# A change to a kernel

A Trainium2 kernel in raw Bass. Each change is traced through the code before it is run; then its result is given, and at the end why.

## The inputs

The reference program's inputs, by name, type and shape:

~~~text
x: float32 [16, 256, 2048]
ctx_1024: float32 [16, 256, 512]
g_xattn: float32 [1]
g_ffn: float32 [1]
L0_xattn_Wq: float32 [256, 256]
L0_xattn_Wk: float32 [256, 256]
L0_xattn_Wv: float32 [256, 256]
L0_xattn_Wskip: float32 [256, 256]
L0_ffn_lora_A: float32 [8, 16, 2048]
L0_ffn_lora_B: float32 [8, 2048, 16]
L0_ffn_W: float32 [2048, 2048]
L0_ffn_bias: float32 [2048]
L0_ffn_lora_weights: float32 [8]
~~~

## The kernel

This version passes the check below. Parts that the changes do not touch are left out, as marked.

~~~python
from contextlib import ExitStack
import concourse.bass as bass
from concourse import mybir
F32 = mybir.dt.float32
F16 = mybir.dt.float16
U32 = mybir.dt.uint32
ALU = mybir.AluOpType
ACT = mybir.ActivationFunctionType
AX = mybir.AxisListType
RMAX = bass.bass_isa.ReduceOp.max
P = 128
EXPONENT = 0x7F800000
TINY = 1e-30
EPS = 1e-5
U_EXP = 10
P_EXP = 14
IN_EXP = 6
GV_EXP = -7
W_EXP = 14
LORA_SCALE = 2.0
def flamingo_kernel(nc, x, ctx_in, g_xattn, g_ffn, wq, wk, wv, wskip, lora_a, lora_b, w, bias,
                    lora_weights, out):
    B, C, N = x.shape
    M = ctx_in.shape[2]
    NADAPT, RANK, D = lora_a.shape
    O = w.shape[0]
    CT = C // P
    MT = M // P
    CH = 512
    NQ = N // CH
    TPC = CH // P
    TPB = N // P
    KT = D // P
    OC = O // CH
    ST = B * C // P
    XPB = CT * NQ
    assert CT == 2 and MT == 4 and NQ == 4 and TPC == 4 and NADAPT * RANK == P
    x1_dram = nc.dram_tensor("x1_scratch", [B, C, N], F32, kind="Internal").ap()
# ... lines 39 to 43 left out
    with ExitStack() as outer:
        def sem(name):
            return outer.enter_context(nc.semaphore(name))
        def keep(name, shape, dt):
            return outer.enter_context(nc.sbuf_tensor(name, shape, dt))
        ident = keep("ident", [P, P], F32)
        xring = keep("xring", [P, 4, D], F32)
        u2 = keep("u2", [P, D], F32)
        bt = keep("bt", [P, O], F32)
        biasg = keep("biasg", [P, O], F32)
        tg = keep("tg", [P, 2], F32)
        coef = keep("coef", [P, 1], F32)
        wabs = keep("wabs", [P, O * D // (P * 1024)], F32)
        minus_half = keep("minus_half", [P, 2], F32)
        idle_pool = keep("idle_pool", [P, 1], F32)
        idle_dve = keep("idle_dve", [P, 1], F32)
        a_nat = xring[:, 1, :]
        w_stage = [xring[:, 2 + i, :].rearrange("p (t d) -> p t d", t=4) for i in range(2)]
        b_nat = u2[:, :].rearrange("p (t n r) -> p t n r", n=NADAPT, r=RANK)
        s_ident0 = sem("s_ident0")
        s_ident = sem("s_ident")
        s_lora_in = sem("s_lora_in")
        s_wstage = [sem("s_wstage0"), sem("s_wstage1")]
        def load_w_block(eng, blk):
            oc, db = blk // 4, blk % 4
            src = w[oc * CH:(oc + 1) * CH, db * 512:(db + 1) * 512].rearrange("(t p) d -> p t d", p=P)
            eng.dma_start(w_stage[blk % 2], src).then_inc(s_wstage[blk % 2], 16)
        with ExitStack() as phase:
            def sb(name, shape, dt):
                return phase.enter_context(nc.sbuf_tensor(name, shape, dt))
            def ps(name):
                return phase.enter_context(nc.psum_tensor(name, [P, CH], F32))
# ... lines 76 to 107 left out
            cscale = sb("cscale", [P, 1], F32)
            e_scale = sb("e_scale", [P, 2], F32)
            a_att = sb("a_att", [P, 2], F32)
            nmax = sb("nmax", [P, 4], F32)
            nbias = sb("nbias", [P, 4], F32)
            rsum = sb("rsum", [P, 4], F32)
            rinv = sb("rinv", [P, 4], F32)
# ... lines 115 to 141 left out
            s_scanned = sem("s_scanned")
# ... lines 143 to 153 left out
            s_ctxl = sem("s_ctxl")
            s_gvh = sem("s_gvh")
            s_gv = sem("s_gv")
            s_energy = sem("s_energy")
            s_nmax = sem("s_nmax")
            s_nbias = sem("s_nbias")
            s_exp = sem("s_exp")
# ... lines 161 to 167 left out
            s_gv_ps = sem("s_gv_ps")
# ... lines 169 to 173 left out
            SCANS = O * D // (P * 1024)
            SPB = SCANS // B
            assert SPB == 2
            w_pieces = w.rearrange("o (h d) -> (o h) d", d=1024).rearrange("(n p) d -> n p d", p=P)
            LAG = 7
            def piece(b, par, s, first):
                if first and s < LAG:
                    return None
                q, rest = divmod(s - LAG if s >= LAG else s - LAG + TPB, 2 * CT)
                return (b, par, q, rest // 2, rest % 2) if s >= LAG else (b - 1, 1 - par, q, rest // 2, rest % 2)
            GV = {9: 0, 10: 1, 11: 2, 12: 3}
            def batches(emit, eng):
                emit(0, 0, True, False)
                with eng.Fori(0, (B - 2) // 2) as i:
                    emit(2 * i + 1, 1, False, False)
                    emit(2 * i + 2, 0, False, False)
                emit(B - 1, (B - 1) % 2, False, True)
            with nc.Block() as block:
                @block.sync
                def _(sp):
# ... lines 194 to 197 left out
                    def load_x(b, par, q):
                        sp.dma_start(xb[:, par, :, q * CH:(q + 1) * CH], x_rows[b, :, :, q * CH:(q + 1) * CH]
                                     ).then_inc(s_x_in[par][q], 16)
# ... lines 201 to 209 left out
                        load_x(0, 0, q)
                    sp.dma_start(biasg[:, :], bias.rearrange("(a n) -> a n", a=1).to_broadcast([P, O])
                                 ).then_inc(s_bias_in, 16)
                    sp.dma_start(a_nat, lora_a.rearrange("n r d -> (n r) d")).then_inc(s_lora_in, 16)
                    for n in range(NADAPT):
                        sp.dma_start(coef[n * RANK:(n + 1) * RANK, :],
                                     lora_weights[n:n + 1].rearrange("(a n) -> a n", a=1).to_broadcast([RANK, 1])
                                     ).then_inc(s_lora_in, 16)
                    load_w_block(sp, 0)
                    load_w_block(sp, 1)
                    for n in range(NADAPT):
                        sp.dma_start(b_nat[:, :, n, :], lora_b[n].rearrange("(p t) r -> p t r", p=P)
                                     ).then_inc(s_lora_in, 16)
                    def emit(b, par, first, last):
                        if not last:
                            sp.wait_ge(s_ctxl, b + 1)
# ... lines 226 to 231 left out
                                if not first:
                                    sp.wait_ge(s_x1_stored[q], 16 * CT * b)
                                load_x(b + 1, 1 - par, q)
                        for q in range(2):
                            for ct in range(CT):
                                store_x1(b, par, q, ct, XPB * b + CT * q + ct)
                    batches(emit, sp)
# ... lines 239 to 254 left out
                    def u_low(b, q):
                        for ct in range(CT):
                            pool.wait_ge(s_uh, 8 * b + 2 * q + ct + 1)
                            cols = slice(q * CH, (q + 1) * CH)
                            nc.gpsimd.tensor_tensor(ul[:, ct, cols], u32[:, ct, :], uh[:, ct, cols],
                                                    ALU.subtract).then_inc(s_ul, 1)
# ... lines 261 to 274 left out
                    def emit(b, par, first, last):
                        if not last:
                            ctx_max(b + 1)
                        u_low(b, 2)
                        u_low(b, 3)
                        if not last:
                            rstd_of(b + 1, 1 - par)
                            u_low(b + 1, 0)
                            u_low(b + 1, 1)
                    batches(emit, pool)
                @block.scalar
                def _(act):
                    act.wait_ge(s_gates_in, 32)
                    nc.scalar.activation(tg[:, :], gates[:, :], ACT.Tanh).then_inc(s_tanh, 1)
                    def ctx_high(b):
                        act.wait_ge(s_csc, 4 * b + 4)
# ... lines 291 to 369 left out
                def _(dve):
# ... lines 371 to 385 left out
                    def normalise(b, par, q):
                        if q == 0:
                            dve.wait_ge(s_rstd, b + 1)
                            dve.wait_ge(s_mean, b + 1)
                        for ct in range(CT):
                            n = 8 * b + 2 * q + ct
                            if not (isinstance(n, int) and n < 2):
                                dve.wait_ge(s_ul, n - 1)
                            nc.vector.tensor_scalar(u32[:, ct, :], xb[:, par, ct, q * CH:(q + 1) * CH],
                                                    mean[:, par, ct:ct + 1], rstd[:, par, ct:ct + 1],
                                                    ALU.subtract, ALU.mult).then_inc(s_u32, 1)
# ... lines 397 to 425 left out
                    def gv_low(b, par, k):
                        dve.wait_ge(s_gvh, 4 * b + k + 1)
                        dst, hi = (gl[:, par, k, :], gh[:, par, k, :]) if k < 2 else \
                            (vl[:, par, 2 * k - 4:2 * k - 2, :].rearrange("p t c -> p (t c)"),
                             vh[:, par, 2 * k - 4:2 * k - 2, :].rearrange("p t c -> p (t c)"))
                        nc.vector.scalar_tensor_tensor(out=dst, in0=ps_gv[k][:, :], scalar=2.0 ** GV_EXP, in1=hi,
                                                       op0=ALU.mult, op1=ALU.subtract).then_inc(s_gv, 1)
# ... lines 433 to 442 left out
                    def row_sum(j, s):
                        dve.wait_ge(s_exp, j + 1)
                        nc.vector.reciprocal(rinv[:, s % 4:s % 4 + 1], rsum[:, s % 4:s % 4 + 1]).then_inc(s_rinv, 1)
# ... lines 446 to 508 left out
                    def emit(b, par, first, last):
                        for s in range(TPB):
                            j = TPB * b + s
                            if not last and s - 1 in GV:
                                gv_low(b + 1, 1 - par, GV[s - 1])
                            row_max(b, par, s)
                            if not (first and s < 1):
                                row_sum(j - 1, (s - 1) % TPB)
# ... lines 517 to 541 left out
                                    normalise(b + 1, 1 - par, 0)
                                if s == 14:
                                    normalise(b + 1, 1 - par, 1)
                    STATS = {3: 0, 6: 1, 9: 2, 11: 3}
                    batches(emit, dve)
                    row_sum(TPB * B - 1, TPB - 1)
                    for s in (TPB - 3, TPB - 2, TPB - 1):
                        p_low(TPB * (B - 1) + s, s)
                    add_piece(piece(B - 1, (B - 1) % 2, TPB - 1, False))
                    for s in range(LAG):
                        add_piece(piece(B, B % 2, s, False))
                @block.tensor
                def _(pe):
                    def split_product(dst, terms, finish):
                        ops = [(lo_l if k == 2 else hi_l, lo_r if k == 1 else hi_r)
# ... lines 557 to 605 left out
                    def transpose_p(j, s):
                        pe.wait_ge(s_pn, j + 1)
                        if not (isinstance(j, int) and j < 2):
                            pe.wait_ge(s_ptl, j - 1)
                        for mt in range(MT):
                            ins = nc.tensor.transpose(ps_t[s % 2][:, mt * P:(mt + 1) * P],
                                                      pf[:, s % 4, mt * P:(mt + 1) * P], ident[:, :])
                        ins.then_inc(s_t, 1)
                    def sum_piece(what, first, last):
                        b, par, q, ct, is_att = what
                        n = XPB * b + CT * q + ct
                        cols = slice(q * CH, (q + 1) * CH)
                        rows = slice(ct * P, (ct + 1) * P)
                        k = 2 * ct + is_att
                        if q == 0 and first:
                            pe.wait_ge(s_gv, k + 1)
                        elif q == 1 and not last:
                            pe.wait_ge(s_gv, 4 * (b + 1) + k + 1)
                        else:
                            pe.wait_ge(s_x1 if is_att else s_skip_add, n - 1)
                        if not is_att:
                            split_product(ps_s[ct][:, :],
# ... lines 628 to 637 left out
                    def emit(b, par, first, last):
                        for s in range(TPB):
                            energy(b, par, s, first)
                            if not last and s in GV:
                                k = GV[s]
                                pe.wait_ge(s_x1 if k % 2 else s_skip_add, XPB * b + k // 2 + 1)
                                g_or_v(b + 1, 1 - par, k)
                            if piece(b, par, s, first):
                                sum_piece(piece(b, par, s, first), first, last)
                            if not (first and s < 2):
                                transpose_p(TPB * b + s - 2, (s - 2) % TPB)
                    batches(emit, pe)
                    for s in range(LAG):
                        sum_piece(piece(B, B % 2, s, False), False, False)
                        if s < 2:
                            transpose_p(TPB * B + s - 2, TPB + s - 2)
        with ExitStack() as phase:
            def sb(name, shape, dt):
                return phase.enter_context(nc.sbuf_tensor(name, shape, dt))
            def ps(name):
                return phase.enter_context(nc.psum_tensor(name, [P, CH], F32))
            wh = sb("wh", [P, OC * KT, CH], F16)
            wl = sb("wl", [P, OC * KT, CH], F16)
            u2h = sb("u2h", [P, 2, KT, P], F16)
            u2l = sb("u2l", [P, 2, KT, P], F16)
            fmax = sb("fmax", [P, 3], F32)
            fmaxa = sb("fmaxa", [P, 3], F32)
            fbound = sb("fbound", [P, 2], F32)
            fpow = sb("fpow", [P, 1], F32)
            frec = sb("frec", [P, 1], F32)
            fscale = sb("fscale", [P, 1], F32)
            a_ffn = sb("a_ffn", [P, 1], F32)
            stats2 = sb("stats2", [P, 4, 6], F32)
            mv2 = sb("mv2", [P, 2], F32)
            vare2 = sb("vare2", [P, 1], F32)
            rstd2 = sb("rstd2", [P, 1], F32)
            ps_w = [ps(f"ps_w{i}") for i in range(4)]
            ps_u = [ps("ps_u0"), ps("ps_u1")]
            ps_f = [ps("ps_f0"), ps("ps_f1")]
            s_bt_ps = sem("s_bt_ps")
            s_bt = sem("s_bt")
            s_fmax = sem("s_fmax")
            s_fmaxa = sem("s_fmaxa")
            s_fsc = sem("s_fsc")
            s_unit = sem("s_unit")
            s_wh = sem("s_wh")
            s_wl = sem("s_wl")
# ... lines 685 to 694 left out
            s_u2l = sem("s_u2l")
            s_f = sem("s_f")
            s_out = sem("s_out")
            def row_tiles(emit, eng):
                for r in range(4):
                    emit(r, 0, r, r == 0, False)
                with eng.Fori(1, ST // 4 - 1) as i:
                    for r in range(4):
                        emit(4 * i + r, i, r, False, False)
                for r in range(4):
                    emit(ST - 4 + r, ST // 4 - 1, r, False, r == 3)
            with nc.Block() as block:
                @block.sync
                def _(sp):
                    def load_row(i, r):
                        sp.dma_start(xring[:, r, :], x1_tiles[i, :, :]).then_inc(s_row_in[r], 16)
                    load_row(0, 0)
                    for blk in range(2, 16):
                        sp.wait_ge(s_unit, 4 * (blk - 1))
                        load_w_block(sp, blk)
                    sp.wait_ge(s_unit, OC * KT)
                    load_row(1, 1)
                    load_row(2, 2)
# ... lines 718 to 730 left out
                    row_tiles(emit, sp)
                    sp.wait_ge(s_out_stored, 16 * (ST - 1 + OC))
                @block.gpsimd
                def _(pool):
                    pool.wait_ge(s_fmax, 3)
                    nc.gpsimd.partition_all_reduce(fmaxa[:, :], fmax[:, :], P, RMAX).then_inc(s_fmaxa, 1)
                    def prepare(i, r):
                        pool.wait_ge(s_vare2, i + 1)
                        nc.gpsimd.tensor_tensor(rstd2[:, :], vare2[:, :], minus_half[:, 0:1],
                                                ALU.pow).then_inc(s_rstd2, 1)
                        pool.wait_ge(s_u2, i + 1)
                        nc.gpsimd.tensor_tensor(xring[:, r, :], xring[:, r, :], biasg[:, :],
                                                ALU.add).then_inc(s_xbias, 1)
                    def emit(i, f, r, first, last):
                        if not last:
                            prepare(i + 1, (r + 1) % 4)
                    prepare(0, 0)
                    row_tiles(emit, pool)
                @block.scalar
                def _(act):
                    act.wait_ge(s_fsc, 7)
                    with act.Fori(0, OC) as oc:
                        for kt in range(KT):
                            act.wait_ge(s_unit, KT * oc + kt + 1)
                            nc.scalar.activation(wh[:, bass.ds(KT * oc + kt, 1), :], ps_w[kt % 4][:, None, :],
                                                 ACT.Copy, scale=fscale[:, 0:1]).then_inc(s_wh, 1)
                    def u2_high(i, r):
                        for k in range(4):
                            act.wait_ge(s_ut, 4 * i + k + 1)
                            nc.scalar.activation(u2h[:, r % 2, 4 * k:4 * k + 4, :].rearrange("p t n -> p (t n)"),
                                                 ps_u[k % 2][:, :], ACT.Copy).then_inc(s_u2h, 1)
                    def emit(i, f, r, first, last):
                        if not last:
                            u2_high(i + 1, r + 1)
                    u2_high(0, 0)
                    row_tiles(emit, act)
                @block.vector
                def _(dve):
                    dve.wait_ge(s_lora_in, 16 * (1 + 2 * NADAPT))
                    for g in range(4):
                        dve.wait_ge(s_bt_ps, g + 1)
                        nc.vector.tensor_scalar(
                            bt[:, :].rearrange("q (p t) -> q t p", t=KT)[:, 4 * g:4 * g + 4, :],
                            ps_w[g][:, :].rearrange("q (t p) -> q t p", t=4), coef[:, 0:1], LORA_SCALE,
                            ALU.mult, ALU.mult).then_inc(s_bt, 1)
                    nc.vector.tensor_reduce(fmax[:, 0:1], a_nat, AX.X, ALU.max,
                                            apply_absolute_value=True).then_inc(s_fmax, 1)
                    nc.vector.tensor_reduce(fmax[:, 2:3], wabs[:, :], AX.X, ALU.max).then_inc(s_fmax, 1)
                    dve.wait_ge(s_bt, 4)
                    nc.vector.tensor_reduce(fmax[:, 1:2], bt[:, :], AX.X, ALU.max,
                                            apply_absolute_value=True).then_inc(s_fmax, 1)
                    dve.wait_ge(s_fmaxa, 1)
                    nc.vector.tensor_tensor(fbound[:, 0:1], fmaxa[:, 0:1], fmaxa[:, 1:2], ALU.mult).then_inc(s_fsc, 1)
                    dve.wait_ge(s_fsc, 1)
                    nc.vector.scalar_tensor_tensor(out=fbound[:, 1:2], in0=fbound[:, 0:1], scalar=float(P),
                                                   in1=fmaxa[:, 2:3], op0=ALU.mult, op1=ALU.add).then_inc(s_fsc, 1)
                    dve.wait_ge(s_fsc, 2)
                    nc.vector.tensor_scalar(frec[:, :], fbound[:, 1:2], TINY, None, ALU.max).then_inc(s_fsc, 1)
                    dve.wait_ge(s_fsc, 3)
                    nc.vector.tensor_scalar(fpow[:, :].bitcast(U32), frec[:, :].bitcast(U32), EXPONENT, None,
                                            ALU.bitwise_and).then_inc(s_fsc, 1)
                    dve.wait_ge(s_fsc, 4)
                    nc.vector.reciprocal(frec[:, :], fpow[:, :]).then_inc(s_fsc, 1)
                    nc.vector.tensor_scalar(a_ffn[:, :], fpow[:, :], tg[:, 1:2], 2.0 ** (-U_EXP - W_EXP),
                                            ALU.mult, ALU.mult).then_inc(s_fsc, 1)
                    dve.wait_ge(s_fsc, 6)
                    nc.vector.tensor_scalar(fscale[:, :], frec[:, :], 2.0 ** W_EXP, None, ALU.mult).then_inc(s_fsc, 1)
                    dve.wait_ge(s_fsc, 7)
                    def prepare(i, f, r):
                        dve.wait_ge(s_row_in[r], 16 * (f + 1))
                        for q in range(4):
                            nc.vector.bn_stats(stats2[:, q, :], xring[:, r, q * CH:(q + 1) * CH]).then_inc(s_stats2, 1)
                        dve.wait_ge(s_stats2, 4 * (i + 1))
                        nc.vector.tensor_copy(idle_dve[:, :], minus_half[:, 0:1])
                        nc.vector.bn_aggr(mv2[:, :], stats2[:, :, :].rearrange("p q s -> p (q s)")).then_inc(s_aggr2, 1)
                        dve.wait_ge(s_aggr2, i + 1)
                        nc.vector.tensor_scalar(vare2[:, :], mv2[:, 1:2], EPS, 2.0 ** (-2 * U_EXP),
                                                ALU.add, ALU.mult).then_inc(s_vare2, 1)
                        dve.wait_ge(s_rstd2, i + 1)
                        if not (isinstance(i, int) and i == 0):
                            dve.wait_ge(s_ut, 4 * i)
                        nc.vector.tensor_scalar(u2[:, :], xring[:, r, :], mv2[:, 0:1], rstd2[:, 0:1],
                                                ALU.subtract, ALU.mult).then_inc(s_u2, 1)
                    def u2_low(i, r, ks):
                        for k in ks:
                            dve.wait_ge(s_u2h, 4 * i + k + 1)
                            nc.vector.tensor_tensor(u2l[:, r % 2, 4 * k:4 * k + 4, :].rearrange("p t n -> p (t n)"),
                                                    ps_u[k % 2][:, :],
                                                    u2h[:, r % 2, 4 * k:4 * k + 4, :].rearrange("p t n -> p (t n)"),
                                                    ALU.subtract).then_inc(s_u2l, 1)
                    def finish(i, r, oc):
# ... lines 822 to 824 left out
                        o = xring[:, r, oc * CH:(oc + 1) * CH]
                        nc.vector.scalar_tensor_tensor(out=o, in0=ps_f[oc % 2][:, :], scalar=a_ffn[:, 0:1], in1=o,
                                                       op0=ALU.mult, op1=ALU.add).then_inc(s_out, 1)
                    prepare(0, 0, 0)
                    with dve.Fori(0, OC) as oc:
                        for kt in range(KT):
                            dve.wait_ge(s_wh, KT * oc + kt + 1)
                            n = bass.ds(KT * oc + kt, 1)
                            nc.vector.scalar_tensor_tensor(
                                out=wl[:, n, :], in0=ps_w[kt % 4][:, None, :], scalar=fscale[:, 0:1],
                                in1=wh[:, n, :], op0=ALU.mult, op1=ALU.subtract).then_inc(s_wl, 1)
                    u2_low(0, 0, range(4))
                    def emit(i, f, r, first, last):
                        if not last:
                            prepare(i + 1, f + (1 if r == 3 else 0), (r + 1) % 4)
                        finish(i, r, 0)
                        if not last:
                            u2_low(i + 1, r + 1, (0, 1))
                        finish(i, r, 1)
                        if not last:
                            u2_low(i + 1, r + 1, (2, 3))
                        finish(i, r, 2)
                        finish(i, r, 3)
                    row_tiles(emit, dve)
                @block.tensor
                def _(pe):
                    pe.wait_ge(s_lora_in, 16 * (1 + 2 * NADAPT))
                    for g in range(4):
                        for t in range(4):
                            ins = nc.tensor.transpose(ps_w[g][:, t * P:(t + 1) * P], b_nat[:, 4 * g + t, :, :].rearrange("p n r -> p (n r)"),
                                                      ident[:, :])
                        ins.then_inc(s_bt_ps, 1)
                    pe.wait_ge(s_bt, 4)
                    def unit(oc, kt):
                        if kt % 4 == 0:
                            pe.wait_ge(s_wstage[(kt // 4) % 2], 32 * oc + 16 * (kt // 8 + 1))
                        if not (isinstance(oc, int) and kt < 4):
                            pe.wait_ge(s_wl, KT * oc + kt - 3)
                        for t in range(4):
                            nc.tensor.matmul(ps_w[kt % 4][:, t * P:(t + 1) * P],
                                             w_stage[(kt // 4) % 2][:, t, (kt % 4) * P:(kt % 4 + 1) * P],
                                             ident[:, :], is_transpose=True, start=t == 0, stop=False)
                        nc.tensor.matmul(ps_w[kt % 4][:, :], a_nat[:, kt * P:(kt + 1) * P],
                                         bt[:, bass.ds(CH * oc, CH)], start=False, stop=True).then_inc(s_unit, 1)
                    for kt in range(KT):
                        unit(0, kt)
                    with pe.Fori(1, OC) as oc:
                        for kt in range(KT):
                            unit(oc, kt)
                    def transpose_rows(i, r, k):
                        n = 4 * i + k
                        if k == 0:
                            pe.wait_ge(s_u2, i + 1)
                        if not (isinstance(n, int) and n < 2):
                            pe.wait_ge(s_u2l, n - 1)
                        for t in range(4):
                            ins = nc.tensor.transpose(ps_u[k % 2][:, t * P:(t + 1) * P],
                                                      u2[:, (4 * k + t) * P:(4 * k + t + 1) * P], ident[:, :])
                        ins.then_inc(s_ut, 1)
                    def product(i, r, oc):
# ... lines 885 to 890 left out
                        for kt in range(KT):
# ... lines 892 to 895 left out
                            ins = nc.tensor.matmul(ps_f[oc % 2][:, :], lo, wh[:, n, :], start=False,
                                                   stop=kt == KT - 1)
                        ins.then_inc(s_f, 1)
                    for k in range(4):
                        transpose_rows(0, 0, k)
                    def emit(i, f, r, first, last):
                        product(i, r, 0)
                        if not last:
                            transpose_rows(i + 1, r + 1, 0)
                            transpose_rows(i + 1, r + 1, 1)
                        product(i, r, 1)
                        if not last:
                            transpose_rows(i + 1, r + 1, 2)
                            transpose_rows(i + 1, r + 1, 3)
                        product(i, r, 2)
                        product(i, r, 3)
                    row_tiles(emit, pe)
_INS = ["x", "ctx_1024", "g_xattn", "g_ffn", "L0_xattn_Wq", "L0_xattn_Wk", "L0_xattn_Wv", "L0_xattn_Wskip",
        "L0_ffn_lora_A", "L0_ffn_lora_B", "L0_ffn_W", "L0_ffn_bias", "L0_ffn_lora_weights"]
def kernel(**inputs):
# ... lines 916 to 921 left out
    for name in _INS:
        a = _np.ascontiguousarray(inputs[name])
        arrays[f"in_{name}"] = a
        args.append(nc.dram_tensor(f"in_{name}", a.shape, _mybir.dt.from_np(a.dtype), kind="ExternalInput").ap())
    args.append(nc.dram_tensor("out_0", inputs["x"].shape, _mybir.dt.float32, kind="ExternalOutput").ap())
# ... lines 927 to 930 left out
~~~

## The check

Each version is built for the chip and then run in the instruction-level simulator with its race detector on. The run must end, and the outputs must be finite and agree with the reference within bounds. A version can fail by a data race, a semaphore race, a deadlock, NaN or inf, wrong values, a read of memory that it has not written, or a refusal by the build. The simulator fills memory that was never written with NaN and refuses most reads of bytes that still belong to an earlier tile.

## Change 1, to the kernel above

~~~diff
--- before.py
+++ after.py
@@ -57,17 +57,22 @@
         minus_half = keep("minus_half", [P, 2], F32)
         idle_pool = keep("idle_pool", [P, 1], F32)
         idle_dve = keep("idle_dve", [P, 1], F32)
+        fscale = keep("fscale", [P, 1], F32)
+        a_ffn = keep("a_ffn", [P, 1], F32)
         a_nat = xring[:, 1, :]
-        w_stage = [xring[:, 2 + i, :].rearrange("p (t d) -> p t d", t=4) for i in range(2)]
+        w_stage = [t.rearrange("p (t d) -> p t d", t=4)
+                   for t in (xring[:, 2, :], xring[:, 3, :], xring[:, 0, :], u2[:, :])]
         b_nat = u2[:, :].rearrange("p (t n r) -> p t n r", n=NADAPT, r=RANK)
         s_ident0 = sem("s_ident0")
         s_ident = sem("s_ident")
         s_lora_in = sem("s_lora_in")
-        s_wstage = [sem("s_wstage0"), sem("s_wstage1")]
+        s_wstage = [sem(f"s_wstage{i}") for i in range(4)]
+        def stage_of(blk):
+            return blk % 4 if blk < 12 else blk % 2
         def load_w_block(eng, blk):
             oc, db = blk // 4, blk % 4
             src = w[oc * CH:(oc + 1) * CH, db * 512:(db + 1) * 512].rearrange("(t p) d -> p t d", p=P)
-            eng.dma_start(w_stage[blk % 2], src).then_inc(s_wstage[blk % 2], 16)
+            eng.dma_start(w_stage[stage_of(blk)], src).then_inc(s_wstage[stage_of(blk)], 16)
         with ExitStack() as phase:
             def sb(name, shape, dt):
                 return phase.enter_context(nc.sbuf_tensor(name, shape, dt))
@@ -108,6 +113,11 @@
             cscale = sb("cscale", [P, 1], F32)
             e_scale = sb("e_scale", [P, 2], F32)
             a_att = sb("a_att", [P, 2], F32)
+            fmax = sb("fmax", [P, 3], F32)
+            fmaxa = sb("fmaxa", [P, 3], F32)
+            fbound = sb("fbound", [P, 2], F32)
+            fpow = sb("fpow", [P, 1], F32)
+            frec = sb("frec", [P, 1], F32)
             nmax = sb("nmax", [P, 4], F32)
             nbias = sb("nbias", [P, 4], F32)
             rsum = sb("rsum", [P, 4], F32)
@@ -154,6 +164,9 @@
             s_ctxl = sem("s_ctxl")
             s_gvh = sem("s_gvh")
             s_gv = sem("s_gv")
+            s_fmax = sem("s_fmax")
+            s_fmaxa = sem("s_fmaxa")
+            s_fsc = sem("s_fsc")
             s_energy = sem("s_energy")
             s_nmax = sem("s_nmax")
             s_nbias = sem("s_nbias")
@@ -210,16 +223,18 @@
                         load_x(0, 0, q)
                     sp.dma_start(biasg[:, :], bias.rearrange("(a n) -> a n", a=1).to_broadcast([P, O])
                                  ).then_inc(s_bias_in, 16)
-                    sp.dma_start(a_nat, lora_a.rearrange("n r d -> (n r) d")).then_inc(s_lora_in, 16)
-                    for n in range(NADAPT):
-                        sp.dma_start(coef[n * RANK:(n + 1) * RANK, :],
-                                     lora_weights[n:n + 1].rearrange("(a n) -> a n", a=1).to_broadcast([RANK, 1])
-                                     ).then_inc(s_lora_in, 16)
-                    load_w_block(sp, 0)
-                    load_w_block(sp, 1)
-                    for n in range(NADAPT):
-                        sp.dma_start(b_nat[:, :, n, :], lora_b[n].rearrange("(p t) r -> p t r", p=P)
-                                     ).then_inc(s_lora_in, 16)
+                    def load_ffn_weights():
+                        sp.dma_start(a_nat, lora_a.rearrange("n r d -> (n r) d")).then_inc(s_lora_in, 16)
+                        for n in range(NADAPT):
+                            sp.dma_start(coef[n * RANK:(n + 1) * RANK, :],
+                                         lora_weights[n:n + 1].rearrange("(a n) -> a n", a=1).to_broadcast([RANK, 1])
+                                         ).then_inc(s_lora_in, 16)
+                        load_w_block(sp, 0)
+                        load_w_block(sp, 1)
+                        load_w_block(sp, 2)
+                        for n in range(NADAPT):
+                            sp.dma_start(b_nat[:, :, n, :], lora_b[n].rearrange("(p t) r -> p t r", p=P)
+                                         ).then_inc(s_lora_in, 16)
                     def emit(b, par, first, last):
                         if not last:
                             sp.wait_ge(s_ctxl, b + 1)
@@ -232,6 +247,8 @@
                                 if not first:
                                     sp.wait_ge(s_x1_stored[q], 16 * CT * b)
                                 load_x(b + 1, 1 - par, q)
+                        if first:
+                            load_ffn_weights()
                         for q in range(2):
                             for ct in range(CT):
                                 store_x1(b, par, q, ct, XPB * b + CT * q + ct)
@@ -282,6 +299,8 @@
                             u_low(b + 1, 0)
                             u_low(b + 1, 1)
                     batches(emit, pool)
+                    pool.wait_ge(s_fmax, 3)
+                    nc.gpsimd.partition_all_reduce(fmaxa[:, :], fmax[:, :], P, RMAX).then_inc(s_fmaxa, 1)
                 @block.scalar
                 def _(act):
                     act.wait_ge(s_gates_in, 32)
@@ -509,8 +528,11 @@
                     def emit(b, par, first, last):
                         for s in range(TPB):
                             j = TPB * b + s
-                            if not last and s - 1 in GV:
-                                gv_low(b + 1, 1 - par, GV[s - 1])
+                            if s - 1 in GV:
+                                if last:
+                                    bt_quarter(GV[s - 1])
+                                else:
+                                    gv_low(b + 1, 1 - par, GV[s - 1])
                             row_max(b, par, s)
                             if not (first and s < 1):
                                 row_sum(j - 1, (s - 1) % TPB)
@@ -542,6 +564,34 @@
                                     normalise(b + 1, 1 - par, 0)
                                 if s == 14:
                                     normalise(b + 1, 1 - par, 1)
+                            elif s == 5:
+                                dve.wait_ge(s_lora_in, 16 * (1 + 2 * NADAPT))
+                                max_of_lora(0, a_nat)
+                            elif s == 14:
+                                dve.wait_ge(s_gv, 4 * B + 4)
+                                max_of_lora(1, bt[:, :])
+                            elif s == 15:
+                                dve.wait_ge(s_scanned, SCANS)
+                                nc.vector.tensor_reduce(fmax[:, 2:3], wabs[:, :], AX.X, ALU.max).then_inc(s_fmax, 1)
+                    def bt_quarter(k):
+                        dve.wait_ge(s_gv_ps, 4 * B + k + 1)
+                        nc.vector.tensor_scalar(
+                            bt[:, :].rearrange("q (p t) -> q t p", t=KT)[:, 4 * k:4 * k + 4, :],
+                            ps_gv[k][:, :].rearrange("q (t p) -> q t p", t=4), coef[:, 0:1], LORA_SCALE,
+                            ALU.mult, ALU.mult).then_inc(s_gv, 1)
+                    def max_of_lora(i, t):
+                        nc.vector.tensor_reduce(fmax[:, i:i + 1], t, AX.X, ALU.max,
+                                                apply_absolute_value=True).then_inc(s_fmax, 1)
+                    def ffn_scale():
+                        dve.wait_ge(s_fmaxa, 1)
+                        nc.vector.tensor_tensor(fbound[:, 0:1], fmaxa[:, 0:1], fmaxa[:, 1:2], ALU.mult).then_inc(s_fsc, 1)
+                        dve.wait_ge(s_fsc, 1)
+                        nc.vector.scalar_tensor_tensor(out=fbound[:, 1:2], in0=fbound[:, 0:1], scalar=float(P),
+                                                       in1=fmaxa[:, 2:3], op0=ALU.mult, op1=ALU.add).then_inc(s_fsc, 1)
+                        dve.wait_ge(s_fsc, 2)
+                        power_of_two(fpow[:, :], frec[:, :], fscale[:, :], fbound[:, 1:2], W_EXP, s_fsc, 2)
+                        nc.vector.tensor_scalar(a_ffn[:, :], fpow[:, :], tg[:, 1:2], 2.0 ** (-U_EXP - W_EXP),
+                                                ALU.mult, ALU.mult).then_inc(s_fsc, 1)
                     STATS = {3: 0, 6: 1, 9: 2, 11: 3}
                     batches(emit, dve)
                     row_sum(TPB * B - 1, TPB - 1)
@@ -550,6 +600,8 @@
                     add_piece(piece(B - 1, (B - 1) % 2, TPB - 1, False))
                     for s in range(LAG):
                         add_piece(piece(B, B % 2, s, False))
+                        if s == 2:
+                            ffn_scale()
                 @block.tensor
                 def _(pe):
                     def split_product(dst, terms, finish):
@@ -611,7 +663,15 @@
                             ins = nc.tensor.transpose(ps_t[s % 2][:, mt * P:(mt + 1) * P],
                                                       pf[:, s % 4, mt * P:(mt + 1) * P], ident[:, :])
                         ins.then_inc(s_t, 1)
-                    def sum_piece(what, first, last):
+                    def transpose_lora_b(k):
+                        if k == 0:
+                            pe.wait_ge(s_lora_in, 16 * (1 + 2 * NADAPT))
+                        for t in range(4):
+                            ins = nc.tensor.transpose(ps_gv[k][:, t * P:(t + 1) * P],
+                                                      b_nat[:, 4 * k + t, :, :].rearrange("p n r -> p (n r)"),
+                                                      ident[:, :])
+                        ins.then_inc(s_gv_ps, 1)
+                    def sum_piece(what, first):
                         b, par, q, ct, is_att = what
                         n = XPB * b + CT * q + ct
                         cols = slice(q * CH, (q + 1) * CH)
@@ -619,7 +679,7 @@
                         k = 2 * ct + is_att
                         if q == 0 and first:
                             pe.wait_ge(s_gv, k + 1)
-                        elif q == 1 and not last:
+                        elif q == 1:
                             pe.wait_ge(s_gv, 4 * (b + 1) + k + 1)
                         else:
                             pe.wait_ge(s_x1 if is_att else s_skip_add, n - 1)
@@ -638,17 +698,20 @@
                     def emit(b, par, first, last):
                         for s in range(TPB):
                             energy(b, par, s, first)
-                            if not last and s in GV:
+                            if s in GV:
                                 k = GV[s]
                                 pe.wait_ge(s_x1 if k % 2 else s_skip_add, XPB * b + k // 2 + 1)
-                                g_or_v(b + 1, 1 - par, k)
+                                if last:
+                                    transpose_lora_b(k)
+                                else:
+                                    g_or_v(b + 1, 1 - par, k)
                             if piece(b, par, s, first):
-                                sum_piece(piece(b, par, s, first), first, last)
+                                sum_piece(piece(b, par, s, first), first)
                             if not (first and s < 2):
                                 transpose_p(TPB * b + s - 2, (s - 2) % TPB)
                     batches(emit, pe)
                     for s in range(LAG):
-                        sum_piece(piece(B, B % 2, s, False), False, False)
+                        sum_piece(piece(B, B % 2, s, False), False)
                         if s < 2:
                             transpose_p(TPB * B + s - 2, TPB + s - 2)
         with ExitStack() as phase:
@@ -660,13 +723,6 @@
             wl = sb("wl", [P, OC * KT, CH], F16)
             u2h = sb("u2h", [P, 2, KT, P], F16)
             u2l = sb("u2l", [P, 2, KT, P], F16)
-            fmax = sb("fmax", [P, 3], F32)
-            fmaxa = sb("fmaxa", [P, 3], F32)
-            fbound = sb("fbound", [P, 2], F32)
-            fpow = sb("fpow", [P, 1], F32)
-            frec = sb("frec", [P, 1], F32)
-            fscale = sb("fscale", [P, 1], F32)
-            a_ffn = sb("a_ffn", [P, 1], F32)
             stats2 = sb("stats2", [P, 4, 6], F32)
             mv2 = sb("mv2", [P, 2], F32)
             vare2 = sb("vare2", [P, 1], F32)
@@ -674,11 +730,6 @@
             ps_w = [ps(f"ps_w{i}") for i in range(4)]
             ps_u = [ps("ps_u0"), ps("ps_u1")]
             ps_f = [ps("ps_f0"), ps("ps_f1")]
-            s_bt_ps = sem("s_bt_ps")
-            s_bt = sem("s_bt")
-            s_fmax = sem("s_fmax")
-            s_fmaxa = sem("s_fmaxa")
-            s_fsc = sem("s_fsc")
             s_unit = sem("s_unit")
             s_wh = sem("s_wh")
             s_wl = sem("s_wl")
@@ -695,6 +746,7 @@
             s_u2l = sem("s_u2l")
             s_f = sem("s_f")
             s_out = sem("s_out")
+            ROWS_AT = {6: 0, 8: 1, 11: 2, 14: 3}
             def row_tiles(emit, eng):
                 for r in range(4):
                     emit(r, 0, r, r == 0, False)
@@ -708,9 +760,12 @@
                 def _(sp):
                     def load_row(i, r):
                         sp.dma_start(xring[:, r, :], x1_tiles[i, :, :]).then_inc(s_row_in[r], 16)
-                    load_row(0, 0)
-                    for blk in range(2, 16):
-                        sp.wait_ge(s_unit, 4 * (blk - 1))
+                    load_w_block(sp, 3)
+                    for blk in range(4, 16):
+                        if blk == 14:
+                            sp.wait_ge(s_unit, 4 * 11)
+                            load_row(0, 0)
+                        sp.wait_ge(s_unit, 4 * (blk - 1 if blk >= 14 else blk - 3))
                         load_w_block(sp, blk)
                     sp.wait_ge(s_unit, OC * KT)
                     load_row(1, 1)
@@ -732,8 +787,6 @@
                     sp.wait_ge(s_out_stored, 16 * (ST - 1 + OC))
                 @block.gpsimd
                 def _(pool):
-                    pool.wait_ge(s_fmax, 3)
-                    nc.gpsimd.partition_all_reduce(fmaxa[:, :], fmax[:, :], P, RMAX).then_inc(s_fmaxa, 1)
                     def prepare(i, r):
                         pool.wait_ge(s_vare2, i + 1)
                         nc.gpsimd.tensor_tensor(rstd2[:, :], vare2[:, :], minus_half[:, 0:1],
@@ -748,66 +801,45 @@
                     row_tiles(emit, pool)
                 @block.scalar
                 def _(act):
-                    act.wait_ge(s_fsc, 7)
-                    with act.Fori(0, OC) as oc:
-                        for kt in range(KT):
-                            act.wait_ge(s_unit, KT * oc + kt + 1)
-                            nc.scalar.activation(wh[:, bass.ds(KT * oc + kt, 1), :], ps_w[kt % 4][:, None, :],
-                                                 ACT.Copy, scale=fscale[:, 0:1]).then_inc(s_wh, 1)
-                    def u2_high(i, r):
-                        for k in range(4):
+                    def w_high(oc, kt):
+                        act.wait_ge(s_unit, KT * oc + kt + 1)
+                        nc.scalar.activation(wh[:, bass.ds(KT * oc + kt, 1), :], ps_w[kt % 4][:, None, :],
+                                             ACT.Copy, scale=fscale[:, 0:1]).then_inc(s_wh, 1)
+                    def u2_high(i, r, ks):
+                        for k in ks:
                             act.wait_ge(s_ut, 4 * i + k + 1)
                             nc.scalar.activation(u2h[:, r % 2, 4 * k:4 * k + 4, :].rearrange("p t n -> p (t n)"),
                                                  ps_u[k % 2][:, :], ACT.Copy).then_inc(s_u2h, 1)
                     def emit(i, f, r, first, last):
                         if not last:
-                            u2_high(i + 1, r + 1)
-                    u2_high(0, 0)
+                            u2_high(i + 1, r + 1, range(4))
+                    with act.Fori(0, OC - 1) as oc:
+                        for kt in range(KT):
+                            w_high(oc, kt)
+                    for kt in range(KT):
+                        w_high(OC - 1, kt)
+                        if kt in ROWS_AT:
+                            u2_high(0, 0, [ROWS_AT[kt]])
                     row_tiles(emit, act)
                 @block.vector
                 def _(dve):
-                    dve.wait_ge(s_lora_in, 16 * (1 + 2 * NADAPT))
-                    for g in range(4):
-                        dve.wait_ge(s_bt_ps, g + 1)
-                        nc.vector.tensor_scalar(
-                            bt[:, :].rearrange("q (p t) -> q t p", t=KT)[:, 4 * g:4 * g + 4, :],
-                            ps_w[g][:, :].rearrange("q (t p) -> q t p", t=4), coef[:, 0:1], LORA_SCALE,
-                            ALU.mult, ALU.mult).then_inc(s_bt, 1)
-                    nc.vector.tensor_reduce(fmax[:, 0:1], a_nat, AX.X, ALU.max,
-                                            apply_absolute_value=True).then_inc(s_fmax, 1)
-                    nc.vector.tensor_reduce(fmax[:, 2:3], wabs[:, :], AX.X, ALU.max).then_inc(s_fmax, 1)
-                    dve.wait_ge(s_bt, 4)
-                    nc.vector.tensor_reduce(fmax[:, 1:2], bt[:, :], AX.X, ALU.max,
-                                            apply_absolute_value=True).then_inc(s_fmax, 1)
-                    dve.wait_ge(s_fmaxa, 1)
-                    nc.vector.tensor_tensor(fbound[:, 0:1], fmaxa[:, 0:1], fmaxa[:, 1:2], ALU.mult).then_inc(s_fsc, 1)
-                    dve.wait_ge(s_fsc, 1)
-                    nc.vector.scalar_tensor_tensor(out=fbound[:, 1:2], in0=fbound[:, 0:1], scalar=float(P),
-                                                   in1=fmaxa[:, 2:3], op0=ALU.mult, op1=ALU.add).then_inc(s_fsc, 1)
-                    dve.wait_ge(s_fsc, 2)
-                    nc.vector.tensor_scalar(frec[:, :], fbound[:, 1:2], TINY, None, ALU.max).then_inc(s_fsc, 1)
-                    dve.wait_ge(s_fsc, 3)
-                    nc.vector.tensor_scalar(fpow[:, :].bitcast(U32), frec[:, :].bitcast(U32), EXPONENT, None,
-                                            ALU.bitwise_and).then_inc(s_fsc, 1)
-                    dve.wait_ge(s_fsc, 4)
-                    nc.vector.reciprocal(frec[:, :], fpow[:, :]).then_inc(s_fsc, 1)
-                    nc.vector.tensor_scalar(a_ffn[:, :], fpow[:, :], tg[:, 1:2], 2.0 ** (-U_EXP - W_EXP),
-                                            ALU.mult, ALU.mult).then_inc(s_fsc, 1)
-                    dve.wait_ge(s_fsc, 6)
-                    nc.vector.tensor_scalar(fscale[:, :], frec[:, :], 2.0 ** W_EXP, None, ALU.mult).then_inc(s_fsc, 1)
-                    dve.wait_ge(s_fsc, 7)
-                    def prepare(i, f, r):
-                        dve.wait_ge(s_row_in[r], 16 * (f + 1))
-                        for q in range(4):
+                    def row_stats(i, f, r, qs):
+                        if qs[0] == 0:
+                            dve.wait_ge(s_row_in[r], 16 * (f + 1))
+                        for q in qs:
                             nc.vector.bn_stats(stats2[:, q, :], xring[:, r, q * CH:(q + 1) * CH]).then_inc(s_stats2, 1)
+                    def row_aggregate(i):
                         dve.wait_ge(s_stats2, 4 * (i + 1))
                         nc.vector.tensor_copy(idle_dve[:, :], minus_half[:, 0:1])
                         nc.vector.bn_aggr(mv2[:, :], stats2[:, :, :].rearrange("p q s -> p (q s)")).then_inc(s_aggr2, 1)
                         dve.wait_ge(s_aggr2, i + 1)
                         nc.vector.tensor_scalar(vare2[:, :], mv2[:, 1:2], EPS, 2.0 ** (-2 * U_EXP),
                                                 ALU.add, ALU.mult).then_inc(s_vare2, 1)
+                    def row_normalise(i, r):
                         dve.wait_ge(s_rstd2, i + 1)
-                        if not (isinstance(i, int) and i == 0):
+                        if isinstance(i, int) and i == 0:
+                            dve.wait_ge(s_unit, KT * (OC - 1))
+                        else:
                             dve.wait_ge(s_ut, 4 * i)
                         nc.vector.tensor_scalar(u2[:, :], xring[:, r, :], mv2[:, 0:1], rstd2[:, 0:1],
                                                 ALU.subtract, ALU.mult).then_inc(s_u2, 1)
@@ -825,18 +857,30 @@
                         o = xring[:, r, oc * CH:(oc + 1) * CH]
                         nc.vector.scalar_tensor_tensor(out=o, in0=ps_f[oc % 2][:, :], scalar=a_ffn[:, 0:1], in1=o,
                                                        op0=ALU.mult, op1=ALU.add).then_inc(s_out, 1)
-                    prepare(0, 0, 0)
-                    with dve.Fori(0, OC) as oc:
+                    def w_low(oc, kt):
+                        dve.wait_ge(s_wh, KT * oc + kt + 1)
+                        n = bass.ds(KT * oc + kt, 1)
+                        nc.vector.scalar_tensor_tensor(
+                            out=wl[:, n, :], in0=ps_w[kt % 4][:, None, :], scalar=fscale[:, 0:1],
+                            in1=wh[:, n, :], op0=ALU.mult, op1=ALU.subtract).then_inc(s_wl, 1)
+                    with dve.Fori(0, OC - 1) as oc:
                         for kt in range(KT):
-                            dve.wait_ge(s_wh, KT * oc + kt + 1)
-                            n = bass.ds(KT * oc + kt, 1)
-                            nc.vector.scalar_tensor_tensor(
-                                out=wl[:, n, :], in0=ps_w[kt % 4][:, None, :], scalar=fscale[:, 0:1],
-                                in1=wh[:, n, :], op0=ALU.mult, op1=ALU.subtract).then_inc(s_wl, 1)
-                    u2_low(0, 0, range(4))
+                            w_low(oc, kt)
+                    for kt in range(KT):
+                        w_low(OC - 1, kt)
+                        if kt < 2:
+                            row_stats(0, 0, 0, (2 * kt, 2 * kt + 1))
+                        if kt == 2:
+                            row_aggregate(0)
+                        if kt == 3:
+                            row_normalise(0, 0)
+                        if kt in ROWS_AT:
+                            u2_low(0, 0, [ROWS_AT[kt]])
                     def emit(i, f, r, first, last):
                         if not last:
-                            prepare(i + 1, f + (1 if r == 3 else 0), (r + 1) % 4)
+                            row_stats(i + 1, f + (1 if r == 3 else 0), (r + 1) % 4, range(4))
+                            row_aggregate(i + 1)
+                            row_normalise(i + 1, (r + 1) % 4)
                         finish(i, r, 0)
                         if not last:
                             u2_low(i + 1, r + 1, (0, 1))
@@ -848,27 +892,24 @@
                     row_tiles(emit, dve)
                 @block.tensor
                 def _(pe):
-                    pe.wait_ge(s_lora_in, 16 * (1 + 2 * NADAPT))
-                    for g in range(4):
-                        for t in range(4):
-                            ins = nc.tensor.transpose(ps_w[g][:, t * P:(t + 1) * P], b_nat[:, 4 * g + t, :, :].rearrange("p n r -> p (n r)"),
-                                                      ident[:, :])
-                        ins.then_inc(s_bt_ps, 1)
-                    pe.wait_ge(s_bt, 4)
                     def unit(oc, kt):
+                        stage = stage_of(4 * (OC - 1) + kt // 4) if isinstance(oc, int) and oc == OC - 1 else kt // 4
                         if kt % 4 == 0:
-                            pe.wait_ge(s_wstage[(kt // 4) % 2], 32 * oc + 16 * (kt // 8 + 1))
-                        if not (isinstance(oc, int) and kt < 4):
+                            if isinstance(oc, int) and oc == OC - 1:
+                                pe.wait_ge(s_wstage[stage], 16 * (OC + kt // 8))
+                            else:
+                                pe.wait_ge(s_wstage[stage], 16 * (oc + 1))
+                        if not (isinstance(oc, int) and oc == 0 and kt < 4):
                             pe.wait_ge(s_wl, KT * oc + kt - 3)
                         for t in range(4):
                             nc.tensor.matmul(ps_w[kt % 4][:, t * P:(t + 1) * P],
-                                             w_stage[(kt // 4) % 2][:, t, (kt % 4) * P:(kt % 4 + 1) * P],
+                                             w_stage[stage][:, t, (kt % 4) * P:(kt % 4 + 1) * P],
                                              ident[:, :], is_transpose=True, start=t == 0, stop=False)
                         nc.tensor.matmul(ps_w[kt % 4][:, :], a_nat[:, kt * P:(kt + 1) * P],
                                          bt[:, bass.ds(CH * oc, CH)], start=False, stop=True).then_inc(s_unit, 1)
                     for kt in range(KT):
                         unit(0, kt)
-                    with pe.Fori(1, OC) as oc:
+                    with pe.Fori(1, OC - 1) as oc:
                         for kt in range(KT):
                             unit(oc, kt)
                     def transpose_rows(i, r, k):
@@ -896,8 +937,10 @@
                             ins = nc.tensor.matmul(ps_f[oc % 2][:, :], lo, wh[:, n, :], start=False,
                                                    stop=kt == KT - 1)
                         ins.then_inc(s_f, 1)
-                    for k in range(4):
-                        transpose_rows(0, 0, k)
+                    for kt in range(KT):
+                        unit(OC - 1, kt)
+                        if kt in ROWS_AT:
+                            transpose_rows(0, 0, ROWS_AT[kt])
                     def emit(i, f, r, first, last):
                         product(i, r, 0)
                         if not last:
~~~

### Trace

1. Hunks in order.
   - `fscale`, `a_ffn` move to the outer stack. `w_stage` grows to four: xring 2, xring 3, xring 0, u2. There are four `s_wstage` semaphores and a `stage_of`.
   - `fmax`, `fmaxa`, `fbound`, `fpow`, `frec` and `s_fmax`, `s_fmaxa`, `s_fsc` move to phase 1.
   - SP: `load_ffn_weights` runs in the first `emit` and adds block 2.
   - Pool: `partition_all_reduce` follows the batches of phase 1.
   - DVE phase 1: `bt_quarter`, `max_of_lora` and the wabs reduce in the last batch; `ffn_scale` in the tail.
   - PE phase 1: `transpose_lora_b` into `ps_gv[k]`; the `q == 1` wait covers the last batch too.
   - Phase 2: new SP block schedule; `w_high`/`w_low`/`unit` peel oc = OC-1 and interleave row 0 through `ROWS_AT`.

2. Stage reuse. With OC = 4 (`range(2, 16)` in the old code) there are 16 blocks. Stage 0 holds blocks 0, 4, 8, 12, 14; stage 1 holds 1, 5, 9, 13, 15; stage 2 holds 2, 6, 10; stage 3 holds 3, 7, 11.
   - Block 4 waits `s_unit` 4, so units 0..3 of block 0 are done. Block 11 waits 32, the end of block 7. Block 12 waits 36, the end of block 8; block 13 waits 40, the end of block 9.
   - Block 14 replaces block 12 and waits 4*13 = 52. Block 15 replaces 13 and waits 56.
   Each wait equals the last unit of the old occupant. `s_unit` sits on the last matmul of a unit, and the Trainium skill's TensorE page says matmuls complete in program order, so the four transposes before it have also read their stage.

3. Semaphore counts of the stages. For oc 0, 1, 2 PE waits `16 * (oc + 1)` on stage kt//4: 16, 32, 48. For oc = 3 the stages are 0, 1, 0, 1 and the waits `16 * (OC + kt // 8)` are 64, 64, 80, 80. Stage 0 receives 16, 32, 48, 64, 80 in that order. Can a later DMA fill an earlier count? Block 14 is issued only after unit 51, and PE waited 64 before unit 48. The same holds for 15 behind 13, and for block 4 behind 0. No two DMAs on one stage semaphore are in flight together.

4. Row 0 and u2. `load_row(0, 0)` writes xring 0 after `s_unit` 44, the end of block 10 (units 40..43), the last user of stage 2. `row_normalise(0, 0)` writes u2 after `dve.wait_ge(s_unit, KT * (OC - 1))` = 48, the end of block 11 (units 44..47). Later `load_row(1, 1)` and the others follow `s_unit` 64, as before, and a_nat is then dead. `row_stats(0, 0, 0, (0, 1))` waits `s_row_in[0]` 16; the second call, (2, 3), follows on the same queue behind that wait. `qs[0]` also works on `range(4)`.

5. u2 as b_nat. b_nat is loaded in phase 1 and read by `transpose_lora_b` after `s_lora_in` reaches 16*(1+2*NADAPT), which counts every contributing DMA. Block 3 overwrites u2 only in phase 2. DVE waits `s_gv_ps` 4B+4 for the last transpose, and the phase's block ends before `load_w_block(sp, 3)`. The deliberate omission of block 3 from the early loads keeps this apart.

6. The last batch on PE and DVE. Pieces are s = 7..10 for q = 0 with k = 0..3, and s = 11..14 for q = 1. `ps_gv` is declared in a left-out line; the waits suggest that it shares banks with the sums.
   - PE s=9: waits `s_skip_add` XPB*b+1, the add of piece s=7. The DVE tail shows `add_piece` of the preceding step after the batches, which fits that add at DVE s=8. PE transposes to `ps_gv[0]` and raises `s_gv_ps` to 4B+1.
   - DVE s=10: `bt_quarter(0)` waits 4B+1 and raises `s_gv`, to 4B+1.
   - PE s=11: `sum_piece` with q=1, k=0 waits 4(b+1)+1 = 4B+1.
   - PE s=12: k=3 waits `s_x1` XPB*b+2, the piece of s=10, added at DVE s=11. DVE s=13 gives `s_gv` 4B+4, and PE s=14 waits for that.
   Each wait points back to an earlier step of the other engine, so no cycle appears. The tail pieces have index 9..15 of 16, hence q = 2 or 3, and never meet the changed `elif q == 1`.
   The old wait was n-1 = XPB*b+ct+1, which the transpose's own wait already implies.

7. Are the new DVE operands ready? coef and a_nat: DVE waits `s_lora_in` at s=5, before `bt_quarter` at s=10. bt: a wait on `s_gv` 4B+4 precedes its reduce, which answers the skill's same-engine read-after-write warning. wabs: `s_scanned` SCANS precedes its reduce. The scan lines are left out; two scans per batch make SCANS over B batches, and nothing printed puts one after step 15 of the last batch.

8. The reduce. `fmax` columns 0, 1, 2 bring `s_fmax` to 3 by DVE s=15. Pool has only `u_low(b, 2)` and `u_low(b, 3)` in the last batch and reaches its wait. DVE asks for `s_fmaxa` after tail piece 2. Pool needs nothing printed from that tail.

9. `ffn_scale`. The first two instructions raise `s_fsc` to 1 and 2, each with a wait between. `power_of_two` is left out; its arguments match the old four-instruction sequence, with base count 2. Does `a_ffn` read `fpow` too early? The reciprocal-then-scale chain in the old order needs a wait after the reciprocal, which follows `fpow`; the body cannot be checked. `tg[:, 1:2]` comes from one tanh of both gates; the attention scale's wait for it is also unseen.

10. Phase 2 starts without waits on `s_fsc`, `s_bt`, `s_lora_in`. fscale and a_ffn are outer tiles, written by DVE before the first block ends. bt: PE itself waited `s_gv` 4B+4. a_nat: PE itself waited `s_lora_in`. The removed ps_w use takes its waits with it, so `unit(0, kt < 4)` has no earlier reader in this phase.

11. Interleave in oc = 3.
    - PE unit(3,4) waits `s_wl` 49, w_low(3,0). Unit(3,6) waits 51. Then `transpose_rows(0,0,0)` waits `s_u2` 1.
    - DVE reaches `row_normalise` after w_low(3,3), which needs unit 51 done, through `s_wh` 52. It is behind PE's position. Pool's rstd2 needs only `s_vare2` 1.
    - ACT after w_high(3,6) waits `s_ut` 1; DVE after w_low(3,6) waits `s_u2h` 1.
    - k=1 at kt=8 has no `s_u2l` wait; k=2 at kt=11 waits `s_u2l` 1, given at DVE kt=6; k=3 at kt=14 waits 2, given at kt=8.
    - PE unit(3,15) waits `s_wl` 60, w_low(3,11), issued before DVE's `u2_low` k=2.
    - SP: block 14 waits 52 and block 15 waits 56; PE reaches both counts before it asks for them at kt=8 and 12. Row 0's load precedes block 14 and waits only 44.
    The order is free of cycles. ps_u banks are reused only after `s_u2l`, and ps_w banks only after `s_wl`.

12. Peeled loops. PE runs 0, Fori 1..2, then 3; ACT and DVE run Fori 0..2, then 3. The totals stay 64 for `s_unit`, `s_wh` and `s_wl`. The skip condition now says `oc == 0`, so unit(3, kt<4) waits 45..48 on `s_wl` as it must.

13. Early load of block 2 into xring 0 in phase 1. No printed phase-1 line uses xring 0; buffer declarations at lines 76 to 107 are left out. bt as a phase-1 target rests on the same gap. The phase-1 growth is some tens of bytes per partition.

14. Weighing. No fault was found. The riskiest new access is the write of `ps_gv[k]` and bt in the last batch, closed by `pe.wait_ge(s_x1 if k % 2 else s_skip_add, XPB * b + k // 2 + 1)` and the `q == 1` wait on `s_gv`. For u2 the wait on `s_unit` 48 closes it. The remaining doubt is in unseen scan and `power_of_two` lines. The forecast is a pass.

Verdict before the run: it passes the check (chance of passing: 82 in 100).

### Result

The version passed the check.

## Why change 1 passed

A near version failed with a data race:

~~~text
PsumBankConflict: PSUM bank conflict (core 0): PE WRITE(ps_w0) and the earlier Activation READ(ps_w0) both use PSUM bank 0, partitions 0-31, and nothing orders them: the earlier instruction is Activation instruction #1089 and engine PE is only synchronized with Activation instructions through #1088.
Prior Instruction I-4691 : ACT Activation out=[dt.float16@wh_set:R[Activation_tmp_4689][[32768, 128], [1, 512]]] in=[dt.float32@ps_w0_set:[[512, 128], [1, 512]], 0, dt.float32@fscale_set:[[1, 128], [1, 1]], 0] func=ActivationFunctionType.Copy  update:S[s_wh]++1
[cut]
~~~

From that version to this one:

~~~diff
--- before.py
+++ after.py
@@ -900,5 +900,5 @@
                             else:
                                 pe.wait_ge(s_wstage[stage], 16 * (oc + 1))
-                        if not (isinstance(oc, int) and kt < 4):
+                        if not (isinstance(oc, int) and oc == 0 and kt < 4):
                             pe.wait_ge(s_wl, KT * oc + kt - 3)
                         for t in range(4):
~~~

The place most easily broken is the peel of `oc == OC - 1`. It makes `oc` a Python integer again, so the old test `isinstance(oc, int) and kt < 4` would also skip the wait in `unit(OC - 1, 0..3)`. Only `unit(0, 0..3)` has no earlier reader of `ps_w` in this phase. The added `oc == 0` keeps `pe.wait_ge(s_wl, KT * oc + kt - 3)` for the last block: 45, 46, 47, 48. Value 45 is `w_low(2, 12)`, which itself waited `s_wh` 45, so both the ACT and the DVE reads of `ps_w[0]` are over before `unit(3, 0)` writes it.

The near version lacked exactly that term. PE's last `s_wl` wait was 44, in `unit(2, 15)`, which covers ACT only through `w_high(2, 11)`. The next activation, `w_high(2, 12)`, reads `ps_w0`. The message says this: PE WRITE(ps_w0) against ACT #1089, synchronized through #1088. The message does not print the loop indices; they follow from the count.

The deciding rule is in the message and in the Trainium skill's PSUM page: two engines must not use one bank and quadrant unordered. That page reports an error and mostly wrong reader data on trn2; the near version on a chip is not run. In the old kernel oc = 3 ran inside `pe.Fori(1, OC)`, was no integer, and always waited.

The trace in hindsight. The forecast was right. Step 12 decided it: it reads the new condition and gives the waits 45..48, which is what the near version lacked. Step 14 ranks `ps_gv` and bt as the riskiest access instead, though step 12 had already closed the `ps_w` reuse. Steps 6, 7, 9 and 13 rested on left-out lines: the `ps_gv` and `add_piece` bodies, the scans, `power_of_two`, and the phase-1 buffer declarations. For these inputs the pass settles the doubts about `a_ffn`, `tg`, the scans and the early use of xring 0 and bt in the simulator; it settles nothing about the chip.

To carry over. When an iteration is peeled from a hardware loop into a Python call, check every `isinstance(index, int)` guard that skips a wait but not the access behind it: unless something else already orders the reuse, it must single out the true first use of the buffer, here `oc == 0`.
